# A change to a kernel

A Trainium2 kernel in raw Bass. Each change is traced through the code before it is run; then its result is given, and at the end why.

## The inputs

From the reference program:

~~~python
kernel_name = 'mk_adaln_ffn_d4_seqx_r4_4dc4d3'
~~~

The reference program's inputs, by name, type and shape:

~~~text
x: float32 [32, 64, 1024]
cond_512: float32 [32, 128]
L0_cond_weights: float32 [4, 64, 64, 3]
L0_cond_biases: float32 [4, 64]
L0_cond_mod_w: float32 [4, 64, 128]
L0_cond_mod_b: float32 [4, 64]
L0_ffn_weight: float32 [1024, 1024]
L0_ffn_bias: float32 [1024]
L1_cond_weights: float32 [4, 64, 64, 3]
L1_cond_biases: float32 [4, 64]
L1_cond_mod_w: float32 [4, 64, 128]
L1_cond_mod_b: float32 [4, 64]
L1_ffn_base_w: float32 [1024, 1024]
L1_ffn_base_b: float32 [1024]
L1_ffn_A: float32 [64, 1024]
L1_ffn_B: float32 [16, 1024, 64]
L1_ffn_router_w: float32 [16, 1024]
L2_cond_weights: float32 [4, 64, 64, 3]
L2_cond_biases: float32 [4, 64]
L2_cond_mod_w: float32 [4, 64, 128]
L2_cond_mod_b: float32 [4, 64]
L2_ffn_W_base: float32 [1024, 1024]
L2_ffn_b_base: float32 [1024]
L2_ffn_W_router: float32 [8, 1024]
L2_ffn_b_router: float32 [8]
L2_ffn_lora_A: float32 [8, 1024, 16]
L2_ffn_lora_B: float32 [8, 16, 1024]
L3_cond_weights: float32 [4, 64, 64, 3]
L3_cond_biases: float32 [4, 64]
L3_cond_mod_w: float32 [4, 64, 128]
L3_cond_mod_b: float32 [4, 64]
L3_ffn_U1: float32 [1024, 256]
L3_ffn_V1: float32 [256, 5504]
L3_ffn_U2: float32 [2752, 256]
L3_ffn_V2: float32 [256, 1024]
L3_ffn_b1: float32 [5504]
L3_ffn_b2: float32 [1024]
~~~

## The kernel

This version passes the check below. Parts that the changes do not touch are left out, as marked.

~~~python
import itertools
from contextlib import ExitStack
import numpy as np
import concourse.bass as bass
from concourse import mybir
F32 = mybir.dt.float32
F32R = mybir.dt.float32r
BF16 = mybir.dt.bfloat16
I32 = mybir.dt.int32
U32 = mybir.dt.uint32
ALU = mybir.AluOpType
ACT = mybir.ActivationFunctionType
# ... lines 13 to 15 left out
DEPTH = 4
P = 128
B = 32
C = 64
L = 1024
NP = B // 2
KB = L // P
HALF = 512
STYLE = 128
NCONV = 4
TAPS = 3
# ... lines 27 to 31 left out
RANK, INTER = 256, 2752
NIB = (INTER + P - 1) // P
LAST_I = INTER - (NIB - 1) * P
SMALL = {1: R1 + E1, 2: E2 + E2 * R2}
PASSES = ((0, 0), (0, 1), (1, 0))
B0, C1, CU, C3, C4, UT, CT = 0, 2 * P, 5 * P, 8 * P, 10 * P, 14 * P, 17 * P
# ... lines 38 to 45 left out
        self.sem, self.n = sem, 0
# ... lines 47 to 76 left out
class Constants:
    def __init__(self, tile):
# ... lines 79 to 82 left out
        self.s_x, self.s_u, self.s_p, self.s_v = (tile(n, [P, DEPTH, B]) for n in ("s_x", "s_u", "s_p", "s_v"))
        self.a2e, self.be2e, self.a3e, self.be3e, self.dem3e = (
            tile(n, [P, DEPTH, B]) for n in ("a2e", "be2e", "a3e", "be3e", "dem3e"))
        self.in0, self.a1, self.be1 = (tile(n, [P, DEPTH, NP]) for n in ("in0", "a1", "be1"))
        self.edge2 = tile("edge2", [P, DEPTH, B, 2])
        self.Z = tile("Z", [P, DEPTH, TAPS, C])
# ... lines 89 to 94 stand in the diff
AHEAD = 6
def load_planes(sp, xin, x_loaded, x_src, p):
    rows = x_src[bass.ds(p * P, P), :].rearrange("(h c) (s m) -> s c h m", h=2, s=2)
    for s in range(2):
        sp.dma_start(xin[s * C:s * C + C, :, :], rows[s]).then_inc(x_loaded, 16)
def load_rows(sp, xin, x_loaded, x_src, p):
    rows = x_src[bass.ds(p * P, P), :].rearrange("(h c) l -> c h l", h=2)
    for s in range(2):
        sp.dma_start(xin[s * C:s * C + C, :, 0:L - s], rows[:, :, s:L]).then_inc(x_loaded, 16)
# ... lines 104 to 106 left out
def program(nc, d, xs):
    with ExitStack() as root:
        sems = {}
        def sem(name):
            if name not in sems:
                sems[name] = root.enter_context(nc.semaphore(name))
            return sems[name]
        steps = {n: Steps(sem("steps_" + n)) for n in ("dve", "pool")}
        ps = root.enter_context(nc.psum_tensor("ps", [P, 8, HALF], F32))
        K = Constants(lambda name, shape, dt=F32: root.enter_context(nc.sbuf_tensor(name, shape, dt)))
        packs = packed(xs[4])
        nbuf = 0
        for layer in range(DEPTH):
            with ExitStack() as keep:
                kept = {}
                def keep_sb(name, shape, dt):
                    kept[name] = keep.enter_context(nc.sbuf_tensor(f"{name}_{layer}", shape, dt))
# ... lines 124 to 128 left out
                    keep_sb("xin", [P, 2, L], F32)
# ... lines 130 to 135 left out
                    keep_sb("b_raw", [P, AHEAD, L], F32)
# ... lines 137 to 151 left out
                conv_phase(nc, layer, d, xs[nbuf], xs[nbuf + 1] if writes_x or layer == 0 else None, pack, K, kept, sem, steps, ps)
                nbuf += writes_x
                if layer == 0:
                    fp8_ffn(nc, xs[nbuf + 1], K, kept, sem, steps, ps)
                    nbuf += 1
                if layer == 1:
# ... lines 158 to 177 stand in the diff
        std = sb("std", [P, DEPTH, NCONV, B])
        dem = sb("dem", [P, DEPTH, NCONV, B])
        tmp = sb("tmp", [P, DEPTH, NCONV, B])
        mark = sb("mark", [P, 1])
        H_flat = kept["H_all"][:, :, :].rearrange("p n l -> p (n l)")
        upn, upt, down = (H_flat[:, i * 2 * DEPTH * TAPS * C:(i + 1) * 2 * DEPTH * TAPS * C].rearrange(
# ... lines 184 to 192 left out
        x_loaded = sem("l0_x_loaded")
# ... lines 194 to 318 left out
            def step(ins):
                steps["dve"](dve, ins)
# ... lines 321 to 385 left out
            def step(ins):
                steps["pool"](pool, ins)
# ... lines 388 to 416 left out
def conv_phase(nc, layer, d, x_src, x_dst, pack, K, kept, sem, steps, ps):
    g0 = NP * layer
    n = layer + 1
    r0 = g0 - NP
    lay = f"l{layer}_"
    with_ffn = layer in (1, 2)
    with ExitStack() as ctx:
        def sb(name, shape, dt=F32):
            return ctx.enter_context(nc.sbuf_tensor(lay + name, shape, dt))
        def sb2(name, shape):
            return [sb(name + "_hi", shape, F32R), sb(name + "_lo", shape, F32R)]
        XE, ones, ident, c_part, c_raw, xin, Z = K.XE, K.ones, K.ident, K.c_part, K.c_raw, K.xin, K.Z[:, layer]
        s_x, s_u, s_p, s_v, a2e, be2e, a3e, be3e, dem3e, in0, a1, be1, edge2, cbias = (
# ... lines 430 to 438 stand in the diff
        if layer == 0:
            xin, xb = kept["xin"], kept["xb"]
            xb_loaded, xb_ready, xb_stored = sem("l0_xb_loaded"), sem("l0_xb_ready"), sem("l0_xb_stored")
            stage = sb("stage", [P, HALF])
            wamax = sb("wamax", [P, KB])
            wr = sb("wr", [P, 1])
# ... lines 445 to 451 stand in the diff
            wsp = sb2("w", [P, KB, L])
            both_m = sb("m", [P, KB, 2 * SMALL[layer]], F32R)
            msp = [both_m[:, :, i * SMALL[layer]:(i + 1) * SMALL[layer]] for i in range(2)]
            small = sb("small", [P, SMALL[layer]])
        if layer == 3:
            u1sp = sb2("u1", [P, KB, RANK])
# ... lines 458 to 480 left out
        with ExitStack() as early:
            def sb_early(name, shape, dt=F32):
                return early.enter_context(nc.sbuf_tensor(lay + name, shape, dt))
            def sb2_early(name, shape):
                return [sb_early(name + "_hi", shape, F32R), sb_early(name + "_lo", shape, F32R)]
# ... lines 486 to 488 left out
            PEs = sb2_early("pe", [P, 2, NP * 3 * (PW + 1)])
# ... lines 490 to 505 stand in the diff
            m_dram = d["ffn1_m" if layer == 1 else "ffn2_m"].rearrange("(k p) o -> p k o", p=P)
            chunks.append((m_dram, msp, KB * SMALL[layer]))
            for k in range(KB):
# ... lines 509 to 531 left out
        def wait_lo(eng, k):
            if k < POOL_CHUNKS:
                eng.wait_ge(lo_by_pool, pool0 + k + 1)
            else:
                eng.wait_ge(lo_by_dve, ch0 - pool0 + k - POOL_CHUNKS + 1)
        zeros_ready, chi_ready, clo_ready = sem("zeros_ready"), sem("chi_ready"), sem("clo_ready")
        xe_ready, e0_done, ue_ready, e1_done, pe_ready, e2_done, ve_ready, e3_done, ey_ready = (sem(s) for s in (
            "xe_ready", "e0_done", "ue_ready", "e1_done", "pe_ready", "e2_done", "ve_ready", "e3_done", "ey_ready"))
        xh_ready, xl_ready, zh_ready, zl_ready = sem("xh_ready"), sem("xl_ready"), sem("zh_ready"), sem("zl_ready")
        a_done, ah_ready, al_ready = sem("a_done"), sem("ah_ready"), sem("al_ready")
        c0_done, uh_ready, ul_ready = sem("c0_done"), sem("uh_ready"), sem("ul_ready")
        g_done, gh_ready, gl_ready = sem("g_done"), sem("gh_ready"), sem("gl_ready")
        g_crossed, g_summed = sem("g_crossed"), sem("g_summed")
        m_done, hs_ready, hs_patched = sem("m_done"), sem("hs_ready"), sem("hs_patched")
        t_done, hh_ready, hl_ready = sem("t_done"), sem("hh_ready"), sem("hl_ready")
        x_loaded = sem("l0_x_loaded" if layer == 0 else "x_loaded")
# ... lines 548 to 564 left out
        if with_ffn:
            bias_loaded, small_read, ffn_done, xr_loaded, xr_biased, xo_ready, x_stored = (sem(s) for s in (
# ... lines 567 to 571 left out
        def _(sp):
# ... lines 573 to 578 left out
            def store_biased(p):
                sp.wait_ge(xb_ready, p + 1)
                sp.dma_start(x_dst[bass.ds(p * P, P), :], xb[:, :]).then_inc(xb_stored, 16)
            def load_chunk(k):
                if k >= SLOTS:
                    wait_lo(sp, k - SLOTS)
                sp.dma_start(staged(k), chunks[k][0]).then_inc(chunk_loaded[k % SLOTS], 16)
            def load_pack():
                sp.dma_start(c_raw[:, :], pack).then_inc(c_loaded, 16)
            def load_residual(p):
                sp.dma_start(xr[:, :], x_src[bass.ds(p * P, P), :]).then_inc(xr_loaded, 16)
            def store(p):
# ... lines 591 to 596 stand in the diff
            if layer == 2:
                sp.dma_start(rank[:, :], d["count8"].partition_broadcast(P)).then_inc(side[4], 16)
# ... lines 599 to 601 left out
            if layer == 0:
# ... lines 603 to 610 left out
                load_blocks(AHEAD_W, KB)
                sp.wait_ge(sem("p_packed_away"), 48)
                load_pack()
            else:
# ... lines 615 to 625 stand in the diff
                    if not first:
                        sp.wait_ge(side[2], p)
                    sp.dma_start(stage[:, :],
                                 d["ffn0_w_halves"][bass.ds(p * P, P), :]).then_inc(half_loaded, 16)
                if with_ffn and not first:
# ... lines 631 to 637 left out
                if with_ffn and not first:
                    sp.wait_ge(x_stored, 16 * (r0 + p))
# ... lines 640 to 642 left out
            if layer == 3:
                for i in range(2):
                    load_gated(sp, d, kept, sem(f"f_w_loaded{i}"), i, i, P)
                sp.dma_start(kept["b1"][:, :, :],
                             d["ffn3_b1"].rearrange("p (g n) -> p g n", g=2)).then_inc(sem("f_const_loaded"), 16)
# ... lines 648 to 655 stand in the diff
                for k in range(AHEAD):
                    sp.dma_start(kept["b_raw"][:, k, :],
                                 d["ffn1_b"][k * P:(k + 1) * P, :]).then_inc(sem("e_b_ahead"), 16)
            if layer == 2:
                sp.wait_ge(xl_ready, 2 * (g0 + NP))
# ... lines 661 to 667 stand in the diff
                pe.wait_ge(xe_ready, n)
                k = 0
                for t in range(TAPS):
                    for ws, ms in PASSES:
                        mm = nc.tensor.matmul(
# ... lines 673 to 678 left out
            def edges_p():
                pe.wait_ge(ue_ready, n)
                pe.wait_ge(g_summed, g0 + 1)
                for h in range(2):
                    rows = slice(h * C, h * C + C)
                    k = 0
                    for t in range(TAPS):
                        for ws, ms in PASSES:
                            mm = nc.tensor.matmul(
# ... lines 688 to 692 left out
            def edges_v():
                pe.wait_ge(pe_ready, n)
                for h in range(2):
                    k = 0
                    for t in range(2):
                        for ws, ms in PASSES:
                            mm = nc.tensor.matmul(
# ... lines 700 to 705 left out
            def edges_y():
                pe.wait_ge(ve_ready, n)
                k = 0
                for t in range(4):
                    for ws, ms in PASSES:
                        moving = VEs[ms].rearrange("p (b s k) -> p s k b", s=3, k=9)[:, :, t:t + 3:2, :]
                        mm = nc.tensor.matmul(
# ... lines 713 to 717 left out
            def conv0(p):
                for h in range(2):
                    conv0_half(p, h)
# ... lines 721 to 730 left out
            def weights_a(p):
                pe.wait_ge(zl_ready, 2 * (g0 + p) + 2)
                wait_pos(pe, al_ready, 2 * (g0 + p))
                k = 0
                for t in range(2):
                    for ws, ms in PASSES:
                        mm = nc.tensor.matmul(
                            ps[:, 2, :].rearrange("p (h k c) -> p h k c", h=2, c=C)[:, :, 1 - t:4 - t, :],
                            c_part[ws][:, CT + t * P:CT + (t + 1) * P], Zs[ms][:, :, :, :],
                            start=(k == 0), stop=(k == 5), skip_group_check=True)
                        k += 1
                mm.then_inc(a_done, 1)
# ... lines 743 to 786 left out
            def ffn(p, ahead):
# ... lines 788 to 798 left out
                for b in range(KB):
                    if first and layer == 3 and b % 4 == 0:
                        wait_lo(pe, b // 4)
                    if layer == 3:
                        for ws, ms in PASSES:
                            mm = nc.tensor.matmul(ps[:, 7, 0:RANK], hsp[ws][:, b, :], u1sp[ms][:, b, :],
                                                  start=(k == 0), stop=(k == 3 * KB - 1))
                            k += 1
                    else:
                        for ws, m in ((0, 2 * SMALL[layer]), (1, SMALL[layer])):
                            mm = nc.tensor.matmul(ps[:, 7, 0:m], hsp[ws][:, b, :], both_m[:, b, 0:m],
# ... lines 810 to 817 left out
                for b in range(KB):
# ... lines 819 to 824 left out
                    for ws, ms in PASSES:
                        for o in range(2):
                            mm = nc.tensor.matmul(ps[:, 5 + o, :], hsp[ws][:, b, :],
# ... lines 828 to 830 left out
                if layer == 2:
                    if first:
                        wait_lo(pe, KB + 1)
                    pe.wait_ge(side[3], side0[3] + p + 1)
                    for k, (ws, ms) in enumerate(PASSES):
                        for o in range(2):
                            mm = nc.tensor.matmul(ps[:, 5 + o, :], gsp[ws][:, :],
                                                  bsp[ms][:, o * HALF:(o + 1) * HALF],
                                                  start=False, stop=(k == 2))
                mm.then_inc(ffn_done, 1)
            def transpose_p(p):
                pe.wait_ge(side[0], side0[0] + p + 1)
# ... lines 843 to 862 stand in the diff
                    weights_a(2)
# ... lines 864 to 881 left out
                if ahead > 1:
                    weights_a(p + 2)
# ... lines 884 to 889 stand in the diff
        def _(act):
            def column(t, p, h):
                return t[:, bass.ds(2 * p + h, 1)]
            def split_x(p):
                act.wait_ge(x_loaded, x0 + x_dmas * (p + 1))
                wait_pos(act, c0_done, 2 * (g0 + p))
                for h in range(2):
                    nc.scalar.activation(Xs[0][:, h, 1:HALF + 1], x_row(h), ACT.Copy,
                                         scale=column(s_x, p, h)).then_inc(xh_ready, 1)
            def split_z(p):
                wait_pos(act, a_done, g0 + p)
                for h in range(2):
                    nc.scalar.activation(Zs[0][:, h, :, :], Z[:, :, :], ACT.Copy,
                                         scale=column(s_v, p, h)).then_inc(zh_ready, 1)
            def read_a(p):
                act.wait_ge(a_done, g0 + p + 1)
                for h in range(2):
                    nc.scalar.activation(As[0][:, h, C:5 * C], ps[:, 2, h * 4 * C:(h + 1) * 4 * C], ACT.Copy,
                                         scale=column(s_p, p, h)).then_inc(ah_ready, 1)
            def read_u(p, h):
                act.wait_ge(c0_done, 2 * (g0 + p) + h + 1)
                nc.scalar.activation(Us[0][:, h, 1:HALF + 1], ps[:, h, :], ACT.Copy,
                                     scale=column(s_u, p, h)).then_inc(uh_ready, 1)
# ... lines 913 to 920 left out
            def read_h(p, h):
# ... lines 922 to 924 left out
                nc.scalar.activation(hs[:, h, :], ps[:, 3 + h, :], ACT.Identity,
                                     bias=EY[:, 1, 0, bass.ds(h * NP + p, 1)],
                                     scale=dem3e[:, bass.ds(h * NP + p, 1)]).then_inc(hs_ready, 1)
# ... lines 928 to 950 left out
            def tail_p(p):
                act.wait_ge(side[1], side0[1] + p + 1)
                nc.scalar.activation(kept["pt_hi"][:, :, bass.ds(p * P, P)],
                                     ps[:, 7, 2 * P:4 * P].rearrange("p (r t) -> p r t", r=2),
                                     ACT.Copy).then_inc(side[2], 1)
            def next_weights():
                act.wait_ge(c_loaded, 16 * (layer + 1))
                act.wait_ge(c0_done, 2 * (g0 + NP))
                nc.scalar.activation(c_part[0][:, :], c_raw[:, :], ACT.Copy).then_inc(chi_ready, 1)
            todo = iter(range(len(chunks)))
# ... lines 961 to 968 stand in the diff
            split_z(1)
            split_x(1)
# ... lines 971 to 974 left out
            def quantise(i):
                act.wait_ge(half_loaded, 16 * (i + 1))
                act.wait_ge(side[3], i + 1)
                nc.scalar.activation(qv[:, :], stage[:, :], ACT.Copy, scale=wr[:, :]).then_inc(side[2], 1)
            def first_pair():
                some_chunks(1)
                read_a(1)
                some_chunks(1)
                split_z(2)
                read_u(1, 0)
                read_u(1, 1)
                some_chunks(2)
# ... lines 987 to 992 stand in the diff
                if layer > 0:
# ... lines 994 to 1003 left out
            def iteration(p, first, ahead):
# ... lines 1005 to 1027 left out
                if ahead:
                    read_u(p + 1, 1)
                    if layer > 0:
# ... lines 1031 to 1036 stand in the diff
            if layer == 0:
                quantise(NP - 1)
            if layer == 3:
                act.wait_ge(sem("f_w_loaded0"), 48)
                nc.scalar.activation(kept["v1_hi"][:, 0, :, :, :].rearrange("p r g i -> p (r g) i"),
                                     kept["v1"][:, 0, :, :, :].rearrange("p r g i -> p (r g) i"),
                                     ACT.Copy).then_inc(sem("f_w_hi"), 1)
                nc.scalar.activation(kept["u2_hi"][:, 0, :], kept["u2"][:, 0, :], ACT.Copy).then_inc(sem("f_w_hi"), 1)
                tail_p(NP - 1)
        @block.vector
        def _(dve):
            def step(ins):
                steps["dve"](dve, ins)
# ... lines 1050 to 1053 left out
            def split_x(p):
                for h in range(2):
                    dve.wait_ge(xh_ready, 2 * (g0 + p) + h + 1)
                    v.scalar_tensor_tensor(Xs[1][:, h, 1:HALF + 1], x_row(h), column(s_x, p, h),
                                           Xs[0][:, h, 1:HALF + 1].bitcast(F32), ALU.mult,
                                           ALU.subtract).then_inc(xl_ready, 1)
            def split_z(p):
                for h in range(2):
                    dve.wait_ge(zh_ready, 2 * (g0 + p) + h + 1)
                    v.scalar_tensor_tensor(Zs[1][:, h, :, :].rearrange("p k c -> p (k c)"),
                                           Z[:, :, :].rearrange("p k c -> p (k c)"), column(s_v, p, h),
                                           Zs[0][:, h, :, :].rearrange("p k c -> p (k c)").bitcast(F32), ALU.mult,
                                           ALU.subtract).then_inc(zl_ready, 1)
# ... lines 1067 to 1153 left out
                                apply_absolute_value=True).then_inc(side[0], 1)
            blocks_left = iter(range(KB if layer == 0 else 0))
# ... lines 1156 to 1173 stand in the diff
                def link(j, ins):
# ... lines 1175 to 1178 left out
                if layer == 1:
                    dve.wait_ge(small_done, r0 + p + 1)
# ... lines 1181 to 1205 left out
                if layer == 2:
# ... lines 1207 to 1232 left out
                    dve.wait_ge(side[2], side0[2] + p + 1)
                    v.tensor_tensor(gsp[1][:, :], ps[:, 7, 3 * P:4 * P], gsp[0][:, :].bitcast(F32),
# ... lines 1235 to 1240 stand in the diff
                    x2 = xr[:, :].rearrange("p (s c m) -> p s c m", s=2, c=2)
                    v.tensor_tensor(x2, ps[:, 5:7, :].rearrange("p c (m s) -> p s c m", s=2), x2, ALU.add).then_inc(xo_ready, 1)
            def tail_p(p):
                dve.wait_ge(side[2], side0[2] + p + 1)
                cols = bass.ds(p * P, P)
                v.tensor_tensor(kept["pt_lo"][:, :, cols],
                                ps[:, 7, 2 * P:4 * P].rearrange("p (r t) -> p r t", r=2),
                                kept["pt_hi"][:, :, cols].bitcast(F32), ALU.subtract).then_inc(side[3], 1)
# ... lines 1249 to 1329 left out
            if layer == 3:
                dve.wait_ge(sem("f_w_hi"), 1)
                v.tensor_tensor(kept["v1_lo"][:, 0, :, :, :].rearrange("p r g i -> p (r g) i"),
                                kept["v1"][:, 0, :, :, :].rearrange("p r g i -> p (r g) i"),
                                kept["v1_hi"][:, 0, :, :, :].rearrange("p r g i -> p (r g) i").bitcast(F32),
                                ALU.subtract).then_inc(sem("f_w_lo"), 1)
                dve.wait_ge(sem("f_w_hi"), 2)
                v.tensor_tensor(kept["u2_lo"][:, 0, :], kept["u2"][:, 0, :], kept["u2_hi"][:, 0, :].bitcast(F32),
                                ALU.subtract).then_inc(sem("f_w_lo"), 1)
                tail_p(NP - 1)
        @block.gpsimd
        def _(pool):
# ... lines 1342 to 1349 stand in the diff
            step(g.memset(As[0][:, :, 5 * C:6 * C].bitcast(F32), 0.0))
            for t in Us:
                step(g.memset(t[:, :, 0:1].bitcast(F32), 0.0))
                last = g.memset(t[:, :, HALF + 1:HALF + 4].bitcast(F32), 0.0)
                if t is Us[1]:
                    last.then_inc(zeros_ready, 1)
                    pool.wait_ge(zeros_ready, 2 * layer + 1)
# ... lines 1357 to 1364 stand in the diff
            if layer == 0:
                pool.wait_ge(sem("l0_bias_loaded"), 16)
            def chunk(k):
                pool.wait_ge(chunk_hi, ch0 + k + 1)
                g.tensor_tensor(chunks[k][1][1], staged(k), chunks[k][1][0].bitcast(F32),
                                ALU.subtract).then_inc(lo_by_pool, 1)
# ... lines 1371 to 1382 left out
            def iteration(p, first, ahead):
# ... lines 1384 to 1389 left out
                if layer == 2:
                    pool.wait_ge(xo_ready, r0 + p + 1)
                    take_edges(g, XE, p, xr[:, :], ones[:, :]).then_inc(xe_taken, 1)
            over_pairs(pool, iteration)
def fp8_ffn(nc, x_dst, K, kept, sem, steps, ps):
    H_all, wq, hmax, w_inv = (kept[n] for n in ("H_all", "wq", "hmax", "w_inv"))
    with ExitStack() as ctx:
        def sb(name, shape, dt=F32):
            return ctx.enter_context(nc.sbuf_tensor("q_" + name, shape, dt))
        amax = sb("amax", [P, 2])
        inv = sb("inv", [P, 3])
        value = sb("value", [P, 2, L])
# ... lines 1402 to 1408 stand in the diff
         quant_ready, mm_done, xo_ready) = (sem(s) for s in names)
        edges_taken = sem("q_edges_taken")
        xr_loaded = [sem(f"q_xr_loaded{s}") for s in range(2)]
        stored = [sem(f"q_stored{s}") for s in range(2)]
# ... lines 1413 to 1420 left out
        def _(sp):
            def load(p, s):
                sp.dma_start(xr[:, s, :], x_dst[bass.ds(p * P, P), :]).then_inc(xr_loaded[s], 16)
            def store(p, s):
                sp.wait_ge(xo_ready, p + 1)
# ... lines 1426 to 1431 stand in the diff
                    load(2 * j + s + 2, s)
            sp.wait_ge(stored[0], 8 * (NP - 2))
# ... lines 1434 to 1441 stand in the diff
                for s in range(2):
                    pool.wait_ge(xo_ready, 2 * j + s + 1)
                    take_edges(nc.gpsimd, K.XE, 2 * j + s, xo[:, s, :], K.ones[:, :]).then_inc(edges_taken, 1)
        @block.scalar
        def _(act):
            act.wait_ge(inv_ready, 1)
            def body(p, s, first):
                if not first:
                    act.wait_ge(quant_ready, p - 1)
# ... lines 1451 to 1456 stand in the diff
            v.tensor_reduce(amax[:, 0:1], hmax[:, :], AX_X, ALU.max).then_inc(amax_part, 1)
            dve.wait_ge(amax_all, 1)
            steps["dve"](dve, v.tensor_reduce(amax[:, 1:2], ps[:, 7, 0:P], AX_X, ALU.max))
            steps["dve"](dve, v.tensor_scalar(inv[:, 0:1], amax[:, 1:2], 1e-12, 1.0 / FP8_MAX, ALU.max, ALU.mult))
            steps["dve"](dve, v.reciprocal(inv[:, 1:2], inv[:, 0:1]))
# ... lines 1462 to 1477 left out
            def finish(p, s, first):
# ... lines 1479 to 1483 left out
                v.scalar_tensor_tensor(xo[:, s, :].rearrange("p (t c m) -> p t c m", t=2, c=2),
                                       ps[:, 2 * s:2 * s + 2, :].rearrange("p c (m t) -> p t c m", t=2),
                                       inv[:, 2:3], xr[:, s, :].rearrange("p (c m t) -> p t c m", t=2, c=2),
                                       ALU.mult, ALU.add).then_inc(xo_ready, 1)
# ... lines 1488 to 1492 left out
            with dve.Fori(1, NP // 2 - 1) as j:
                quantise(2 * j + 1, 1, False)
                finish(2 * j, 0, False)
                quantise(2 * j + 2, 0, False)
# ... lines 1497 to 1502 stand in the diff
            pe.wait_ge(amax_part, 1)
            nc.tensor.transpose(ps[:, 7, 0:P], amax[:, 0:1].broadcast_to([P, P]),
                                K.ident[:, :]).then_inc(amax_all, 1)
            def body(p, s, first):
                pe.wait_ge(quant_ready, p + 1)
                if not first:
                    pe.wait_ge(xo_ready, p - 1)
                for k in range(KB):
                    for o in range(2):
                        mm = nc.tensor.matmul(ps[:, 2 * s + o, :], quant[:, s, k, :],
                                              wq[:, k, o * HALF:(o + 1) * HALF],
# ... lines 1514 to 1519 stand in the diff
        def sb(name, shape, dt=F32):
            return ctx.enter_context(nc.sbuf_tensor("e_" + name, shape, dt))
        ident = K.ident
        stage = sb("stage", [P, 2, L])
        bsp = [sb("b_hi", [P, KB, L], F32R), sb("b_lo", [P, KB, L], F32R)]
# ... lines 1525 to 1531 stand in the diff
                                    "mm_done", "xo_ready", "edges_taken"))
        loaded, xr_loaded, stored = ([sem(f"e_{n}{s}") for s in range(2)] for n in (
            "b_loaded", "xr_loaded", "stored"))
        def raw(k):
            return kept["b_raw"][:, k, :] if k < AHEAD else stage[:, k - AHEAD, :]
        block = ctx.enter_context(nc.Block())
        @block.sync
        def _(sp):
            def load(p, s):
                sp.dma_start(xr[:, s, :], x_src[bass.ds(p * P, P), :]).then_inc(xr_loaded[s], 16)
            def store(p, s):
                sp.wait_ge(xo_ready, p + 1)
                sp.dma_start(x_dst[bass.ds(p * P, P), :], xo[:, s, :]).then_inc(stored[s], 16)
            for k in range(AHEAD, KB):
# ... lines 1546 to 1551 stand in the diff
                    load(2 * j + s + 2, s)
            sp.wait_ge(stored[0], 8 * (NP - 2))
# ... lines 1554 to 1561 stand in the diff
                pe.wait_ge(g_ready, p + 1)
                if not (isinstance(p, int) and p == 0):
                    pe.wait_ge(gl_ready, p)
                for k in range(KB):
# ... lines 1566 to 1569 left out
            def product(p, s, first):
# ... lines 1571 to 1574 left out
                for k in range(KB):
                    if isinstance(p, int) and p == 0:
                        pe.wait_ge(b_lo, k + 1)
                    for ws, ms in PASSES:
                        for o in range(2):
                            mm = nc.tensor.matmul(ps[:, 2 + 2 * s + o, :], gsp[ws][:, s, k, :],
# ... lines 1581 to 1592 left out
                transposes(2 * j + 2, 0, False)
                product(2 * j + 1, 1, False)
# ... lines 1595 to 1600 stand in the diff
                act.wait_ge(t_done, p + 1)
                if not first:
                    act.wait_ge(mm_done, p - 1)
                nc.scalar.activation(gsp[0][:, s, :, :], ps[:, 0:2, :].rearrange("p c (k t) -> p (c k) t", t=P),
                                     ACT.Copy).then_inc(gh_ready, 1)
            def split_b(k):
                nc.scalar.activation(bsp[0][:, k, :], raw(k), ACT.Copy).then_inc(b_hi, 1)
# ... lines 1608 to 1610 left out
            for k in range(1, KB):
                if k >= AHEAD:
                    act.wait_ge(loaded[k - AHEAD], 16)
                split_b(k)
            hi(1, 1, True)
# ... lines 1616 to 1621 stand in the diff
            def build(p, s, first):
# ... lines 1623 to 1627 left out
            def lo(p, s):
                dve.wait_ge(gh_ready, p + 1)
                v.tensor_tensor(gsp[1][:, s, :, :], ps[:, 0:2, :].rearrange("p c (k t) -> p (c k) t", t=P),
                                gsp[0][:, s, :, :].bitcast(F32), ALU.subtract).then_inc(gl_ready, 1)
# ... lines 1632 to 1637 stand in the diff
                v.tensor_tensor(xo[:, s, :].rearrange("p (t c m) -> p t c m", t=2, c=2),
                                ps[:, 2 + 2 * s:4 + 2 * s, :].rearrange("p c (m t) -> p t c m", t=2),
                                xr[:, s, :].rearrange("p (t c m) -> p t c m", t=2, c=2),
                                ALU.add).then_inc(xo_ready, 1)
# ... lines 1642 to 1660 left out
            turn(1, True)
            with dve.Fori(2, NP // 2 - 1) as j:
# ... lines 1663 to 1668 stand in the diff
        def _(pool):
            with pool.Fori(0, NP // 2) as j:
                for s in range(2):
                    pool.wait_ge(xo_ready, 2 * j + s + 1)
                    take_edges(nc.gpsimd, K.XE, 2 * j + s, xo[:, s, :], K.ones[:, :]).then_inc(edges_taken, 1)
def rows_of(short):
    return LAST_I if short else P
def load_gated(sp, d, kept, loaded, i, s, m):
    v1_dram = d["ffn3_v1"].rearrange("(r p) (g i) -> p r g i", p=P, g=2)
# ... lines 1678 to 1684 stand in the diff
    with ExitStack() as ctx:
        def sb(name, shape, dt=F32):
            return ctx.enter_context(nc.sbuf_tensor("f_" + name, shape, dt))
        v1, u2, b1, v2 = (kept[n] for n in ("v1", "u2", "b1", "v2"))
        v1sp, u2sp, v2sp = ([kept[n + "_hi"], kept[n + "_lo"]] for n in ("v1", "u2", "v2"))
        bias_n = sb("bias_n", [P, L])
# ... lines 1691 to 1700 stand in the diff
            sem("f_" + s) for s in (
                "const_loaded", "w_hi", "w_lo", "v2_hi", "v2_lo", "gu_done", "silu_ready",
                "prod_ready", "ah_ready", "al_ready", "z_done", "zh_ready", "zl_ready", "o_done", "xo_ready",
                "xr_biased", "bias_ready", "bias_loaded"))
        w_loaded, stored = ([sem(f"f_{n}{s}") for s in range(2)] for n in ("w_loaded", "stored"))
# ... lines 1706 to 1952 left out
def kernel(**inputs):
# ... lines 1954 to 1961 left out
    xs = [d["x"]]
    for i in range(n_buf - 1):
        xs.append(nc.dram_tensor(f"x_{i + 1}", (B * C, L), F32, kind="Internal").ap())
    xs.append(nc.dram_tensor("out", (B * C, L), F32, kind="ExternalOutput").ap())
# ... lines 1966 to 1968 left out
~~~

## The check

Each version is built for the chip and then run in the instruction-level simulator with its race detector on. The run must end, and the outputs must be finite and agree with the reference within bounds. A version can fail by a data race, a semaphore race, a deadlock, NaN or inf, wrong values, a read of memory that it has not written, or a refusal by the build. The simulator fills memory that was never written with NaN and refuses most reads of bytes that still belong to an earlier tile.

## Change 1, to the kernel above

~~~diff
--- before.py
+++ after.py
@@ -89,6 +89,43 @@
         self.c_part = [tile("c_hi", [P, CW], F32R), tile("c_lo", [P, CW], F32R)]
         self.xin = tile("xin", [P, 2, HALF])
         self.c_raw = tile("c_raw", [P, CW])
+        self.Xs = [tile("x_hi", [P, 2, HALF + 2], F32R), tile("x_lo", [P, 2, HALF + 2], F32R)]
+        self.Zs = [tile("z_hi", [P, 2, TAPS, C], F32R), tile("z_lo", [P, 2, TAPS, C], F32R)]
+        self.rows = tile("rows", [P, 2, L])
+    def split_first_hi(self, nc, act, n, sem):
+        act.wait_ge(sem("x_loaded"), 32 * NP * (n - 1) + 32)
+        act.wait_ge(sem("c0_done"), 2 * NP * n)
+        for h in range(2):
+            nc.scalar.activation(self.Xs[0][:, h, 1:HALF + 1], self.xin[:, h, :], ACT.Copy,
+                                 scale=self.s_x[:, n, h:h + 1]).then_inc(sem("xh_ready"), 1)
+        act.wait_ge(sem("a_done"), NP * n)
+        for h in range(2):
+            nc.scalar.activation(self.Zs[0][:, h, :, :], self.Z[:, n, :, :], ACT.Copy,
+                                 scale=self.s_v[:, n, h:h + 1]).then_inc(sem("zh_ready"), 1)
+    def split_first_lo(self, nc, dve, n, sem):
+        for h in range(2):
+            dve.wait_ge(sem("xh_ready"), 2 * NP * n + h + 1)
+            nc.vector.scalar_tensor_tensor(self.Xs[1][:, h, 1:HALF + 1], self.xin[:, h, :], self.s_x[:, n, h:h + 1],
+                                           self.Xs[0][:, h, 1:HALF + 1].bitcast(F32), ALU.mult,
+                                           ALU.subtract).then_inc(sem("xl_ready"), 1)
+        for h in range(2):
+            dve.wait_ge(sem("zh_ready"), 2 * NP * n + h + 1)
+            nc.vector.scalar_tensor_tensor(self.Zs[1][:, h, :, :].rearrange("p k c -> p (k c)"),
+                                           self.Z[:, n, :, :].rearrange("p k c -> p (k c)"), self.s_v[:, n, h:h + 1],
+                                           self.Zs[0][:, h, :, :].rearrange("p k c -> p (k c)").bitcast(F32),
+                                           ALU.mult, ALU.subtract).then_inc(sem("zl_ready"), 1)
+    def first_conv0(self, nc, pe, ps, n, sem):
+        pe.wait_ge(sem("clo_ready"), n)
+        pe.wait_ge(sem("ul_ready"), 2 * NP * n)
+        for h in range(2):
+            pe.wait_ge(sem("xl_ready"), 2 * NP * n + h + 1)
+            k = 0
+            for t in range(2):
+                for ws, ms in PASSES:
+                    mm = nc.tensor.matmul(ps[:, h, :], self.c_part[ws][:, B0 + t * P:B0 + (t + 1) * P],
+                                          self.Xs[ms][:, h, t:t + HALF], start=(k == 0), stop=(k == 5))
+                    k += 1
+            mm.then_inc(sem("c0_done"), 1)
 POOL_CHUNKS = 3
 SLOTS = 4
 AHEAD_W = 4
@@ -158,20 +195,20 @@
                     expert_delta(nc, d, xs[nbuf], xs[nbuf + 1], K, kept, sem, steps, ps)
                     nbuf += 1
                 if layer == 3:
-                    gated_ffn(nc, d, xs[nbuf], xs[nbuf + 1], kept, sem, steps, ps)
+                    gated_ffn(nc, d, xs[nbuf], xs[nbuf + 1], K, kept, sem, steps, ps)
                     nbuf += 1
 def prepare(nc, d, x_src, packs, K, kept, sem, steps, ps):
     with ExitStack() as ctx:
         def sb(name, shape, dt=F32):
             return ctx.enter_context(nc.sbuf_tensor("p_" + name, shape, dt))
         style = sb("style", [P, B])
-        mod_w1 = sb("mod_w1", [P, DEPTH, NCONV, C])
+        mod_w1 = K.c_raw[:, 0:DEPTH * NCONV * C].rearrange("p (l i c) -> p l i c", l=DEPTH, i=NCONV)
         mod_w = sb("mod_w", [P, DEPTH, NCONV, 2, C])
         mod_b = sb("mod_b", [P, DEPTH, NCONV])
         wT = sb("wT", [P, DEPTH, NCONV, TAPS, C])
         w1n = sb("w1n", [P, DEPTH, TAPS, C])
         sq = sb("sq", [C, DEPTH, NCONV, TAPS, C])
-        wsq = sb("wsq", [C, DEPTH, NCONV, 2, C])
+        wsq = K.rows[0:C, :, :].rearrange("p a b -> p (a b)").rearrange("p (l i h c) -> p l i h c", l=DEPTH, i=NCONV, h=2)
         S = sb("S", [P, DEPTH, NCONV, B])
         S2 = sb("S2", [P, DEPTH, NCONV, B])
         var = sb("var", [P, DEPTH, NCONV, B])
@@ -430,9 +467,8 @@
             t[:, layer] for t in (K.s_x, K.s_u, K.s_p, K.s_v, K.a2e, K.be2e, K.a3e, K.be3e, K.dem3e, K.in0, K.a1,
                                   K.be1, K.edge2, K.cbias))
         EY = sb("EY", [P, 3, 2, B])
-        Xs = sb2("x", [P, 2, HALF + 2])
+        Xs, Zs = K.Xs, K.Zs
         Us = sb2("u", [P, 2, HALF + 4])
-        Zs = sb2("z", [P, 2, TAPS, C])
         As = [sb("a_hi", [P, 2, 6 * C], F32R), sb("a_lo", [P, 2, 4 * C], F32R)]
         Gs = sb2("g", [P, 2, HALF])
         g_f = sb("g_f", [P, 2, HALF])
@@ -445,7 +481,7 @@
             qv = sb("qv", [P, HALF])
             qm = sb("qm", [P, HALF])
         else:
-            stage = kept["b_raw"] if layer == 1 else sb("stage", [P, SLOTS, KB * SMALL[2] if layer == 2 else L])
+            stage = kept["b_raw"] if layer == 1 else sb("stage", [P, SLOTS if layer == 2 else 2, KB * SMALL[2] if layer == 2 else L])
         if with_ffn:
             carrier = sb("carrier", [P, 3])
             bias = sb("bias", [P, L])
@@ -490,16 +526,16 @@
             UEs = sb2_early("ue", [P, NP * 3, UW])
             ue_f = sb_early("ue_f", [P, NP, 3 * UW])
             pe_f = sb_early("pe_f", [P, B * 3, PW + 1])
-            ve_f = sb_early("ve_f", [P, B, 27])
-            bias_n = sb_early("bias_n", [P, L]) if with_ffn else None
-        hs = sb("hs", [P, 2, HALF])
+            ve_f = K.rows[:, 1, 0:B * 27].rearrange("p (b k) -> p b k", b=B)
+            bias_n = K.rows[:, 0, :]
+        hs = K.rows[:, 1, :].rearrange("p (h m) -> p h m", h=2)
         if layer > 0:
             hsp = sb2("h", [P, KB, P])
             VEs = [t[:, :, :].rearrange("p k m -> p (k m)")[:, 0:B * 27] for t in hsp]
         else:
             VEs = [t[:, :] for t in sb2("ve", [P, B * 27])]
         if with_ffn:
-            xr = sb("xr", [P, L])
+            xr = K.rows[:, 0, :]
         chunks = []
         if with_ffn:
             w_dram = d["ffn1_w" if layer == 1 else "ffn2_w"].rearrange("(k p) o -> k p o", p=P)
@@ -591,6 +627,7 @@
                 sp.wait_ge(xo_ready, r0 + p + 1)
                 sp.dma_start(x_dst[bass.ds(p * P, P), :], xr[:, :]).then_inc(x_stored, 16)
             if with_ffn:
+                sp.wait_ge(sem(("q_stored0", "e_stored0")[layer - 1]), 8 * NP)
                 sp.dma_start(bias_n[:, :], d[f"ffn{layer}_bias"].partition_broadcast(P)).then_inc(bias_loaded, 16)
             if layer == 1:
                 sp.dma_start(iota[:, :], d["count16"].partition_broadcast(P)).then_inc(side[4], 16)
@@ -615,11 +652,17 @@
                 load_next(1, 2 * g0 + 2)
                 for k in range(2, len(chunks)):
                     load_chunk(k)
+                if layer == 3:
+                    sp.wait_ge(sem("x_stored"), 16 * r0)
+                else:
+                    for s in range(2):
+                        sp.wait_ge(sem(("q_stored", "e_stored")[layer - 1] + str(s)), 8 * NP)
             if with_ffn:
                 sp.wait_ge(clo_ready, layer)
                 load_pack()
                 sp.wait_ge(c_loaded, 16 * (layer + 1))
                 sp.wait_ge(ey_ready, n)
+                wait_lo(sp, 0)
                 load_residual(0)
             def iteration(p, first, ahead):
                 if layer == 0:
@@ -648,8 +691,6 @@
                 sp.dma_start(kept["v2"][:, :, :],
                              d["ffn3_v2"].rearrange("(r p) o -> p r o", p=P)).then_inc(sem("f_const_loaded"), 16)
             over_pairs(sp, iteration)
-            if layer == 0:
-                sp.wait_ge(xb_stored, 16 * NP)
             if layer == 1:
                 for k in range(len(chunks) - SLOTS, len(chunks)):
                     wait_lo(sp, k)
@@ -661,7 +702,6 @@
                 load_planes(sp, xin, x_loaded, x_dst, 0)
             if with_ffn:
                 store(NP - 1)
-                sp.wait_ge(x_stored, 16 * (r0 + NP))
         @block.tensor
         def _(pe):
             def edges_u():
@@ -843,20 +883,20 @@
                 for r in range(2):
                     mm = nc.tensor.transpose(ps[:, 7, (2 + r) * P:(3 + r) * P], pr[:, r * P:(r + 1) * P], ident[:, :])
                 mm.then_inc(side[1], 1)
-            pe.wait_ge(zeros_ready, 2 * layer + 1)
-            if layer > 0:
-                pe.wait_ge(clo_ready, layer)
-            conv0(0)
+            if layer == 0:
+                pe.wait_ge(zeros_ready, 1)
+                conv0(0)
             weights_a(0)
             edges_u()
+            pe.wait_ge(zeros_ready, 2 * layer + 1)
             weights_g(0)
             def iteration(p, first, ahead):
                 if first:
+                    weights_a(1)
+                    conv0(1)
                     edges_p()
-                    weights_a(1)
                     main(0)
                     edges_v()
-                    conv0(1)
                     edges_y()
                     weights_g(1)
                     transpose_h(0)
@@ -884,6 +924,8 @@
                 if layer > 0:
                     ffn(p, ahead)
             over_pairs(pe, iteration)
+            if layer == 2:
+                K.first_conv0(nc, pe, ps, 3, sem)
             if layer == 3:
                 transpose_p(NP - 1)
         @block.scalar
@@ -961,8 +1003,9 @@
             def some_chunks(count):
                 for k in itertools.islice(todo, count):
                     chunk(k)
-            split_x(0)
-            split_z(0)
+            if layer == 0:
+                split_x(0)
+                split_z(0)
             read_u(0, 0)
             read_u(0, 1)
             read_a(0)
@@ -987,6 +1030,8 @@
                 act.wait_ge(ey_ready, n)
                 if layer == 0:
                     act.wait_ge(sem("p_packed_away"), 48)
+                elif layer < 3:
+                    act.wait_ge(sem(("q_stored1", "e_stored1")[layer - 1]), 8 * NP)
                 read_h(0, 0)
                 read_h(0, 1)
                 cross_g(1)
@@ -1031,6 +1076,8 @@
                         split_g(p + 1)
                 elif with_ffn:
                     next_weights()
+                    if layer == 2:
+                        K.split_first_hi(nc, act, 3, sem)
                 if layer > 0:
                     tail(p)
             over_pairs(act, iteration)
@@ -1156,18 +1203,20 @@
             def some_maxima(count):
                 for k in itertools.islice(blocks_left, count):
                     wmax(k)
-            split_x(0)
+            if layer == 0:
+                split_x(0)
             edges_x()
-            split_z(0)
+            if layer == 0:
+                split_z(0)
             read_u(0, 0)
             read_u(0, 1)
             read_a(0)
             split_z(1)
+            split_x(1)
             dve.wait_ge(zeros_ready, 2 * layer + 2)
             edges_u()
             some_maxima(1)
             sum_g(0)
-            split_x(1)
             split_g(0)
             some_maxima(1)
             def tail(p):
@@ -1235,6 +1284,8 @@
                                     ALU.subtract).then_inc(side[3], 1)
                     dve.wait_ge(side[3], side0[3] + p + 1)
                     v.tensor_copy(tau[:, 0:1], tau[:, 0:1]).then_inc(small_read, 1)
+                if layer == 2 and isinstance(p, int) and p == NP - 1:
+                    K.split_first_lo(nc, dve, 3, sem)
                 if with_ffn:
                     dve.wait_ge(ffn_done, r0 + p + 1)
                     dve.wait_ge(xr_biased, r0 + p + 1)
@@ -1342,8 +1393,9 @@
             def step(ins):
                 steps["pool"](pool, ins)
             g = nc.gpsimd
-            for t in Xs:
-                step(g.memset(t[:, :, 0:HALF + 2:HALF + 1].bitcast(F32), 0.0))
+            if layer == 0:
+                for t in Xs:
+                    step(g.memset(t[:, :, 0:HALF + 2:HALF + 1].bitcast(F32), 0.0))
             step(g.memset(g_f[0:C, :, 0:C], 0.0))
             step(g.memset(g_f[C:P, :, TAPS7:HALF], 0.0))
             step(g.memset(As[0][:, :, 0:C].bitcast(F32), 0.0))
@@ -1357,8 +1409,10 @@
                 else:
                     step(last)
             step(g.memset(pe_f[:, :, :], 0.0))
-            step(g.memset(ve_f[:, :, :], 0.0))
-            g.memset(EY[:, :, :, :], 0.0).then_inc(zeros_ready, 1)
+            step(g.memset(EY[:, :, :, :], 0.0))
+            if with_ffn:
+                pool.wait_ge(sem(("q_stored1", "e_stored1")[layer - 1]), 8 * NP)
+            g.memset(ve_f[:, :, :], 0.0).then_inc(zeros_ready, 1)
             def biased(p):
                 pool.wait_ge(xb_loaded, 16 * (p + 1))
                 g.tensor_tensor(xb[:, :], xb[:, :], kept["bias"][:, :], ALU.add).then_inc(xb_ready, 1)
@@ -1402,7 +1456,7 @@
         magic = sb("magic", [P, 2, L])
         quant = sb("quant", [P, 2, KB, P], BF16)
         xr = sb("xr", [P, 2, L])
-        xo = sb("xo", [P, 2, L])
+        xo = K.rows
         names = ("amax_part", "amax_all", "inv_ready", "value_ready", "mask_ready", "magic_ready",
                  "sum_ready", "quant_ready", "q_mm_done", "q_xo_ready")
         (amax_part, amax_all, inv_ready, value_ready, mask_ready, magic_ready, sum_ready,
@@ -1426,6 +1480,7 @@
                 sp.dma_start(x_dst[bass.ds(p * P, P), :], xo[:, s, :]).then_inc(stored[s], 16)
             load(0, 0)
             load(1, 1)
+            sp.wait_ge(sem("l0_xb_stored"), 16 * NP)
             with sp.Fori(0, NP // 2 - 1) as j:
                 for s in range(2):
                     store(2 * j + s, s)
@@ -1434,8 +1489,6 @@
             load_planes(sp, K.xin, sem("x_loaded"), x_dst, 0)
             store(NP - 2, 0)
             store(NP - 1, 1)
-            for s in range(2):
-                sp.wait_ge(stored[s], 8 * NP)
         @block.gpsimd
         def _(pool):
             with pool.Fori(0, NP // 2) as j:
@@ -1451,6 +1504,7 @@
                 nc.scalar.activation(value[:, s, :].unsqueeze(1), H_all[:, bass.ds(p, 1), :], ACT.Copy,
                                      scale=inv[:, 1:2]).then_inc(value_ready, 1)
             turns(act, body)
+            K.split_first_hi(nc, act, 1, sem)
         @block.vector
         def _(dve):
             v = nc.vector
@@ -1497,6 +1551,7 @@
                 finish(2 * j + 1, 1, False)
             quantise(NP - 1, 1, False)
             finish(NP - 2, 0, False)
+            K.split_first_lo(nc, dve, 1, sem)
             finish(NP - 1, 1, False)
         @block.tensor
         def _(pe):
@@ -1514,6 +1569,8 @@
                                               start=(k == 0), stop=(k == KB - 1))
                 mm.then_inc(mm_done, 1)
             turns(pe, body)
+            pe.wait_ge(xo_ready, NP - 1)
+            K.first_conv0(nc, pe, ps, 1, sem)
 def expert_delta(nc, d, x_src, x_dst, K, kept, sem, steps, ps):
     comb, res = kept["comb"], kept["res"]
     with ExitStack() as ctx:
@@ -1525,7 +1582,7 @@
         G = sb("G", [P, 2, E1, R1])
         gsp = [sb("gt_hi", [P, 2, KB, P], F32R), sb("gt_lo", [P, 2, KB, P], F32R)]
         xr = sb("xr", [P, 2, L])
-        xo = sb("xo", [P, 2, L])
+        xo = K.rows
         b_dram = d["ffn1_b"].rearrange("(k p) o -> k p o", p=P)
         (b_hi, b_lo, g_ready, t_done, gh_ready, gl_ready, mm_done, xo_ready, edges_taken) = (
             sem("e_" + s) for s in ("b_hi", "b_lo", "g_ready", "t_done", "gh_ready", "gl_ready",
@@ -1546,6 +1603,7 @@
                 sp.dma_start(raw(k), b_dram[k]).then_inc(loaded[k - AHEAD], 16)
             load(0, 0)
             load(1, 1)
+            sp.wait_ge(sem("x_stored"), 16 * NP)
             with sp.Fori(0, NP // 2 - 1) as j:
                 for s in range(2):
                     store(2 * j + s, s)
@@ -1554,8 +1612,6 @@
             load_planes(sp, K.xin, sem("x_loaded"), x_dst, 0)
             store(NP - 2, 0)
             store(NP - 1, 1)
-            for s in range(2):
-                sp.wait_ge(stored[s], 8 * NP)
         @block.tensor
         def _(pe):
             def transposes(p, s, first):
@@ -1595,6 +1651,7 @@
             transposes(NP - 1, 1, False)
             product(NP - 2, 0, False)
             product(NP - 1, 1, False)
+            K.first_conv0(nc, pe, ps, 2, sem)
         @block.scalar
         def _(act):
             def hi(p, s, first):
@@ -1616,6 +1673,7 @@
             with act.Fori(1, NP // 2) as j:
                 hi(2 * j, 0, False)
                 hi(2 * j + 1, 1, False)
+            K.split_first_hi(nc, act, 2, sem)
         @block.vector
         def _(dve):
             v = nc.vector
@@ -1632,6 +1690,8 @@
             def finish(p, s, first):
                 dve.wait_ge(mm_done, p + 1)
                 dve.wait_ge(xr_loaded[s], 8 * (p - s) + 16)
+                if first and s == 0:
+                    dve.wait_ge(sem("x_stored"), 16 * NP)
                 if not first:
                     dve.wait_ge(stored[s], 8 * (p - s))
                     dve.wait_ge(edges_taken, p - 1)
@@ -1663,6 +1723,7 @@
                 turn(j, False)
             lo(NP - 1, 1)
             finish(NP - 3, 1, False)
+            K.split_first_lo(nc, dve, 2, sem)
             finish(NP - 2, 0, False)
             finish(NP - 1, 1, False)
         @block.gpsimd
@@ -1678,7 +1739,7 @@
     for r in range(2):
         sp.dma_start(kept["v1"][:, s, r, :, 0:m], v1_dram[:, r, :, bass.ds(i * P, m)]).then_inc(loaded, 16)
     sp.dma_start(kept["u2"][0:m, s, :], d["ffn3_u2"][bass.ds(i * P, m), :]).then_inc(loaded, 16)
-def gated_ffn(nc, d, x_src, x_dst, kept, sem, steps, ps):
+def gated_ffn(nc, d, x_src, x_dst, K, kept, sem, steps, ps):
     pt = [kept["pt_hi"], kept["pt_lo"]]
     T = B * C // 2
     NT = T // P
@@ -1691,10 +1752,10 @@
         bias = sb("bias", [P, L])
         gate = sb("gate", [P, 2, HALF])
         prod = sb("prod", [P, 2, HALF])
-        asp = [sb("a_hi", [P, 2, HALF], F32R), sb("a_lo", [P, 2, HALF], F32R)]
+        asp = [t[:, :, 0:HALF] for t in K.Xs]
         zsp = [sb("z_hi", [P, 2, T], F32R), sb("z_lo", [P, 2, T], F32R)]
         xr = sb("xr", [P, NT, L])
-        xo = sb("xo", [P, 2, L])
+        xo = K.rows
         (const_loaded, w_hi, w_lo, v2_hi, v2_lo, gu_done, silu_ready, prod_ready, ah_ready, al_ready,
          z_done, zh_ready, zl_ready, o_done, xo_ready, xr_biased,
          bias_ready, bias_loaded) = (
~~~

### Trace

1. The hunks, in order.
 - `Constants` gains `Xs` (8,224 B per partition), `Zs` (3,072 B) and `rows` (8,192 B), plus helpers that split and convolve pair 0 of layer n early.
 - `prepare` puts `mod_w1` in `c_raw` and `wsq` in `rows`.
 - Conv phase: `Xs`, `Zs` come from K. `ve_f` and `hs` are `rows[:,1]`, `bias_n` and `xr` are `rows[:,0]`. The layer 3 stage has two slots.
 - Sync queue: end-of-block store waits go, and waits on `q_stored*`, `e_stored*`, `x_stored`, `xb_stored` appear in later blocks.
 - PE: pair 0's conv leaves layers 1 to 3, and `weights_a(1)`, `conv0(1)` precede `edges_p`.
 - ACT and DVE: pair 0 splits leave layers 1 to 3, and DVE's `split_x(1)` moves up.
 - Pool: the Xs pad memsets run only in layer 0, and the `ve_f` memset is last.
 - FFN phases: `xo = K.rows`, `asp` views `K.Xs`, helpers are called near the ends.

2. Shapes. `mod_w1` needs 4·4·64 = 1,024 columns. `CT` is 17·128 = 2,176, so a pack reaching that region is wide enough. `wsq` needs 4·4·2·64 = 2,048 columns, exactly 2·1,024. `ve_f` uses 32·27 = 864 of 1,024 columns, and `hs` uses 2·512. All fit. Whether another hidden part of `prepare` uses `c_raw` is left out.

3. Layer 3 has two stage slots while `load_chunk` still speaks of `SLOTS`. Can chunk 2 or 3 overrun? PE waits `wait_lo(pe, b // 4)` with b = 0 and 4, hence chunks 0 and 1. The view is 4·256 = 1,024 columns each. Two chunks occupy two slots, and the loop from 2 has no trips.

4. Space. New persistent bytes are 19,488. Conv phases give back the 11,296 of Xs and Zs, plus `hs`, `xr` and 8,192 of stage in layer 3. The FFN phases give back 8,192 of `xo`, and the gated one another 8,192 of `asp`. The total cannot be formed from the printed allocations.

5. Layer 0 to `fp8_ffn`: `load(0,0)` and `load(1,1)` read `xs[1]` before `xb_stored >= 256`. Are rows 0 and 1 stored? There is one `xb` buffer, so loading pair 15 into it likely waits for earlier stores; that wait's line is left out. Load 2 onwards follows the full wait. In-place stores follow the corresponding residual loads through `xo_ready`.

6. `fp8_ffn` to layer 1. Each parity makes 8 stores of 16, so 8·NP = 128 is the full count. Before `store(15,1)`, DVE's `finish(15)` waits `stored[1] >= 8·14 = 112`, and Sync waits `stored[0] >= 112` before `store(14,0)`, so only stores 14 and 15 can remain open. Pair 1, which `load_next(1, ...)` may read, is stored. Later pairs follow the two added waits for 128. In SBUF, `bias_n` enters `rows[:,0]` after `q_stored0 >= 128`, and the `ve_f` memset touches `rows[:,1]` after `q_stored1 >= 128`. The source is persistent, so no allocation can take its bytes.

7. Layer 1 to expert phase. The last store reads `rows[:,0]`. `finish(0)` overwrites it only after `x_stored >= 256`. Sync loads pairs 0 and 1 first, whose stores were awaited between residual loads, then waits for 256 before pair 2. Layer 2 uses `e_stored*` at 128 in the same places. Layer 3 waits `16*r0` = 16·32 = 512, the two layers' 32 stores. Its `ve_f` and `hs` use half 1, while layer 2's last store reads half 0.

8. Does `hs` destroy `ve_f`? `read_h(0,0)` follows `ey_ready`, which follows the `edges_y` product of VEs, hence both splits of `ve_f`. Does the residual destroy `bias_n`? Sync waits `ey_ready` and `wait_lo(sp, 0)`. The instruction reading `bias_n` is left out; chunk 0's lo on Pool is the printed witness. Chunks beyond four already made Sync wait for it, so it adds no deadlock.

9. Helper counts, n = 1: `x_loaded >= 32` from the two plane DMAs, `c0_done >= 32`, `a_done >= 16`. All were reached by layer 0 except the load, which Sync issues after `stored[0] >= 112`, before `store(14,0)`. n = 2 asks 544 and n = 3 asks 1,056, each one pair past a full layer. Splits write columns 1 to 512, so the pads zeroed in layer 0 survive until the gated phase reuses Xs, when no conv remains.

10. PSUM in the fp8 tail: pair 14 occupies banks 0 and 1. PE waits `xo_ready >= 15`, so `finish(14)` has read them. DVE next does `split_first_lo`, then `finish(15)` on banks 2 and 3. PE's pair 15 product was issued earlier, so no cycle forms. The Trainium skill's PSUM page makes a same-bank overlap of two engines an error; here the banks differ.

11. Expert tail: transposes fill banks 0 and 1, read by `hi(15)` and `lo(15)`. DVE issues `lo(15)`, `finish(13)`, then the split lo that PE's conv awaits. `xl_ready` therefore follows both readers. `load_planes` needs stores through 13, and `finish(13)` precedes the split. No loop.

12. Layer 2 tail: ACT's split awaits Sync's planes, which need `xl_ready >= 96` and stores before pair 15. These come from tail(14) or earlier. DVE's split at p = 15 depends on ACT work placed before ACT's tail. PE's conv awaits `ul_ready >= 96` and `clo_ready >= 3`, supplied by `next_weights`. `over_pairs` is left out, so an integer last p is taken from the existing peeled style.

13. PE reorder: `weights_a(1)` needs `zl_ready` and `al_ready` of pair 0, and `conv0(1)` needs `xl_ready` of pair 1. DVE now does `read_a(0)`, `split_z(1)`, `split_x(1)` before `edges_u`, and ACT does `split_z(1)`, `split_x(1)` right after `read_a(0)`. None waits on `edges_p`. The edge banks are left out; `edges_y` already followed `conv0(1)`. The zero wait still precedes `weights_g(0)`, which is the first pad reader.

14. Weighing: no printed line yields a fault. The riskiest access is reuse of `rows` under in-flight stores, closed by the 128-count waits and `x_stored` waits. Residual risk lies in space, the bias reader and the hidden edge banks. The forecast is a pass.

Verdict before the run: it passes the check (chance of passing: 77 in 100).

### Result

The version failed with a data race.

~~~text
RaceCondition: Single-core race (core 0)
READ(l0_u_hi) without proper synchronization with prior op WRITE(l0_u_hi) which is Activation instruction #73, but this READ is only synchronized with Activation instructions through #68.
Prior Instruction I-938 : ACT Activation wait:S[c0_done]>=3 out=[dt.float32r@l0_u_hi_set+1:[[1032, 128], [1, 512]]] in=[dt.float32@ps_set:[[4096, 128], [1, 512]], 0, dt.float32@s_u_set+2:[[128, 128], [1, 1]], 0] func=ActivationFunctionType.Copy  update:S[uh_ready]++1
Current Instruction I-534 :  PE Matmult wait:S[ul_ready]>=1 out=[dt.float32@ps_set+1536:[[4096, 128], [1, 512]]] in=[dt.float32r@l0_u_hi_set:[[1032, 128], [1, 512]], dt.float32r@l0_g_hi_set+384:[[1024, 128], [1, 128]]] start_tensor_calc=True stop_tensor_calc=False tile_size=(128, 128) tile_position=(0, 0) 
~~~

## Trying a fix

PE's Matmult I-534 reads `l0_u_hi` half 0 into bank 3: it is `main(0)`. The write is ACT's I-938, waiting `c0_done>=3`, reading bank 0 with scale `s_u` column 2: `read_u(1, 0)`. `Us` has one buffer, and `conv0(0)` gives the first two `c0_done` counts. The third comes from `conv0(1)`, formerly issued after `main(0)`, so count 3 also said that pair 0's reads were over. The change puts `conv0(1)` before `edges_p` and `main(0)`; ACT can then replace pair 0's U while `main(0)` still needs it. A repair can let `main(0)` complete before that count. Its old place after `edges_v()` also keeps `edges_p` results consumed before banks 0 and 1 are rewritten, should a left-out line share them. `weights_a(1)` may stay early: the reader of `As`, likely `weights_g(0)`, precedes it.

~~~diff
--- before.py
+++ after.py
@@ -894,8 +894,8 @@
                 if first:
                     weights_a(1)
-                    conv0(1)
                     edges_p()
                     main(0)
                     edges_v()
+                    conv0(1)
                     edges_y()
                     weights_g(1)
~~~

With `conv0(1)` behind `main(0)`, the third `c0_done` count again follows every read of pair 0's `Us`, in all four layers. The order was already free of deadlock before the change, and the earlier splits of pair 1 wait on nothing in it. Risks are faults hidden so far: the early `weights_a(1)`, the shared `rows` in later layers, the helpers at the phase ends, and the left-out reader of `bias_n`. A pass is somewhat likelier than not. Chance of passing: 70 in 100.

The patched version passed the check.

The run confirms that returning `conv0(1)` behind `main(0)` cures the fault; nothing was run on a chip. The patch takes back the early place of `conv0(1)`, and the place after `edges_v()` is later than `Us` needs, chosen by a guess about left-out edge banks. Keeping `weights_a(1)` early also rests on left-out lines, since the reader of `As` is only presumed. The forecast's "The order was already free of deadlock before the change" does not cover the whole patched order: `weights_a(1)` still precedes `edges_p()`, where it formerly followed.

## Why change 1 failed

The rule that decides is that a count orders only what was issued before the matmul that makes it. By the Trainium skill's PSUM page matmuls complete in program order, so the old queue order, through the `c0_done` count, protected the single buffer `Us`; no printed wait of `read_u` names `main`. A chip would be harmed: by the skill's architecture page engines run in parallel and order only through semaphores, so `main(0)` could read pair 1's values.

The trace in hindsight. Step 13 went wrong. It asked whether the moved matmuls could start and which splits feed them, and closed with "None waits on `edges_p`". It never asked what other engines inferred from `c0_done`. The printed `read_u` waits `c0_done` at `2 * (g0 + p) + h + 1` and writes `Us[0]`, which has no pair index, and `first_pair` calls it for both halves with no printed wait between. Step 14's "no printed line yields a fault" is false too, given that wait and the new queue order, though the lines in which `main` reads `Us` are left out and only the message shows them.

Step 13 also calls `weights_g(0)` "the first pad reader". In layers 1 to 3 `first_conv0` reads `self.Xs[ms][:, h, t:t + HALF]`, whose column 0 is a pad, before it. That slip is harmless, since those pads were zeroed in layer 0, and the patched version passed with it. The same step's "`zl_ready` and `al_ready` of pair 0" holds for `al_ready` only: `weights_a(1)` waits `zl_ready` at `2 * (g0 + p) + 2`, which is pair 1's split.

Step 6 attributes `stored[1] >= 8·14` to the fp8 `finish`. A wait of that form is printed in the `finish` of `expert_delta`; the fp8 `finish` lines that could hold it are left out. The arithmetic, 112 for seven odd stores, is right. The other recounted thresholds (32, 544, 1,056, 512, 96) stand.

To carry over. When a producer is moved earlier in one engine's queue, list every wait on its semaphore and check which older reads and writes that count used to prove finished, above all for a single buffer that the waiter overwrites.
